# A change to a kernel

A Trainium2 kernel in Tile for eight cores. Each change is traced through the code before it is run; then its result is given, and at the end why.

## The inputs

From the reference program:

~~~python
kernel_name = 'mk_hybrid_d1_jaxref_r8_7d6f32'
~~~

The reference program's inputs, by name, type and shape, before any split over the cores:

~~~text
L0_attn_a_x: bfloat16 [8, 512, 128]
L0_attn_a_gamma: bfloat16 [128]
L0_attn_a_beta: bfloat16 [128]
L0_attn_a_W_in: bfloat16 [128, 512]
L0_attn_a_W_conv: bfloat16 [256, 4]
L0_attn_a_b_conv: bfloat16 [256]
L0_attn_a_W_x: bfloat16 [256, 40]
L0_attn_a_W_dt: bfloat16 [8, 256]
L0_attn_a_b_dt: bfloat16 [256]
L0_attn_a_A_log: bfloat16 [256, 16]
L0_attn_a_Dskip: bfloat16 [256]
L0_attn_a_W_out: bfloat16 [256, 128]
L0_attn_b_W1: bfloat16 [128, 512]
L0_attn_b_b1: bfloat16 [512]
L0_attn_b_W2: bfloat16 [128, 512]
L0_attn_b_b2: bfloat16 [512]
L0_attn_b_Wz: bfloat16 [512, 512]
L0_attn_b_bz: bfloat16 [512]
L0_attn_b_Wh: bfloat16 [512, 512]
L0_attn_b_bh: bfloat16 [512]
L0_attn_b_Wo: bfloat16 [512, 128]
L0_attn_b_bo: bfloat16 [128]
L0_ffn_w_up: bfloat16 [512, 128]
L0_ffn_w_down: bfloat16 [128, 512]
~~~

## The kernel

This version passes the check below.

~~~python
import concourse.bass as bass
import concourse.tile as tile
from concourse import mybir
F32 = mybir.dt.float32
BF16 = mybir.dt.bfloat16
ALU = mybir.AluOpType
ACT = mybir.ActivationFunctionType
X = mybir.AxisListType.X
NCH = 4
N = 16
def input_shard_spec():
    return {"L0_attn_a_x": (("core_a", "core_b", "hbm"), None, None)}
def kernel(tc: tile.TileContext, ins: dict, outs: list) -> None:
    nc = tc.nc
    P = 128
    x_in = ins["L0_attn_a_x"]
    out = outs[0]
    import contextlib
    with contextlib.ExitStack() as es:
        cst = es.enter_context(tc.tile_pool(name="cst", bufs=1))
        wrk = es.enter_context(tc.tile_pool(name="wrk", bufs=2))
        sml = es.enter_context(tc.tile_pool(name="sml", bufs=4))
        drm = es.enter_context(tc.tile_pool(name="drm", bufs=1, space=bass.MemoryType.DRAM))
        psm = es.enter_context(tc.tile_pool(name="psm", bufs=4, space=bass.MemoryType.PSUM))
        psy = es.enter_context(tc.tile_pool(name="psy", bufs=1, space=bass.MemoryType.PSUM))
        psb = es.enter_context(tc.tile_pool(name="psb", bufs=3, space=bass.MemoryType.PSUM))
        every = cst.tile([P, NCH, 8, P], BF16, name="every")
        cc = es.enter_context(
            tc.collective(replica_groups=[list(range(8))], shared_outs=[every[:]], sems=NCH)
        )
        def ps(name, shape=(128, 512), dt=F32):
            return psm.tile(list(shape), dt, tag="mm", name=name)
        def ld(name, shape, src, eng=None, dt=BF16):
            t = cst.tile(list(shape), dt, name=name)
            (eng or nc.sync).dma_start(out=t[:], in_=src)
            return t
        xt = cst.tile([P, NCH, P], BF16, name="xt")
        xsrc = x_in[0].rearrange("(c p) d -> p c d", p=P)
        nc.sync.dma_start(out=xt[:, 0:2], in_=xsrc[:, 0:2])
        win = ld("win", [P, 512], ins["L0_attn_a_W_in"][:, :], nc.scalar)
        wcb = ld("wcb", [P, 1024], ins["L0_attn_a_W_conv"][:, :].rearrange("d k -> (d k)").partition_broadcast(P), nc.scalar)
        nc.sync.dma_start(out=xt[:, 2:4], in_=xsrc[:, 2:4])
        def col(ap):
            return ap.rearrange("(h p) -> p h", p=P)
        gam = ld("gam", [P, 1], ins["L0_attn_a_gamma"].rearrange("(h p) -> p h", p=P))
        bet = ld("bet", [P, 1], ins["L0_attn_a_beta"].rearrange("(h p) -> p h", p=P))
        wx = ld("wx", [P, 2, 40], ins["L0_attn_a_W_x"].rearrange("(h p) f -> p h f", p=P), nc.scalar)
        wdt = ld("wdt", [8, 256], ins["L0_attn_a_W_dt"][:, :])
        bcv = ld("bcv", [P, 2], col(ins["L0_attn_a_b_conv"]))
        bdt = ld("bdt", [P, 2], col(ins["L0_attn_a_b_dt"]))
        alog = ld("alog", [P, 2, N], ins["L0_attn_a_A_log"].rearrange("(h p) n -> p h n", p=P))
        dsk = ld("dsk", [P, 2], col(ins["L0_attn_a_Dskip"]))
        wout = ld("wout", [P, 2, P], ins["L0_attn_a_W_out"].rearrange("(h p) d -> p h d", p=P))
        wup0 = ld("wup0", [P, 4, P], ins["L0_ffn_w_up"].rearrange("(j p) d -> p j d", p=P))
        wdn0 = ld("wdn0", [P, 512], ins["L0_ffn_w_down"][:, :])
        w1 = ld("w1", [P, 512], ins["L0_attn_b_W1"][:, :])
        w2 = ld("w2", [P, 512], ins["L0_attn_b_W2"][:, :])
        wz = ld("wz", [P, 4, 512], ins["L0_attn_b_Wz"].rearrange("(j p) f -> p j f", p=P))
        wh = ld("wh", [P, 4, 512], ins["L0_attn_b_Wh"].rearrange("(j p) f -> p j f", p=P))
        wo = ld("wo", [P, 4, P], ins["L0_attn_b_Wo"].rearrange("(j p) d -> p j d", p=P))
        brow = cst.tile([1, 4 * 512 + 128], BF16, name="brow")
        for i, nm in enumerate(["b1", "b2", "bz", "bh", "bo"]):
            w = 512 if i < 4 else 128
            nc.sync.dma_start(out=brow[:, i * 512 : i * 512 + w], in_=ins["L0_attn_b_" + nm].rearrange("(o f) -> o f", o=1))
        onesq = cst.tile([P, P], BF16, name="onesq")
        nc.gpsimd.memset(onesq[:], 1.0)
        ident = cst.tile([P, P], BF16, name="ident")
        nc.gpsimd.affine_select(
            out=ident[:], in_=onesq[:], pattern=[[-1, P]], compare_op=ALU.is_equal,
            fill=0.0, base=0, channel_multiplier=1,
        )
        onesf = cst.tile([P, P], F32, name="onesf")
        nc.gpsimd.memset(onesf[:], 1.0)
        half = cst.tile([P, 2], F32, name="half")
        nc.gpsimd.memset(half[:], 0.5)
        mhalf = cst.tile([P, 1], F32, name="mhalf")
        nc.gpsimd.memset(mhalf[:], -0.5)
        hT = cst.tile([P, 3 + 512], BF16, name="hT")
        nc.gpsimd.memset(hT[:, 0:3], 0.0)
        gamf = cst.tile([P, 1], F32, name="gamf")
        betf = cst.tile([P, 1], F32, name="betf")
        nc.gpsimd.tensor_copy(gamf[:], gam[:])
        nc.gpsimd.tensor_copy(betf[:], bet[:])
        bcvf = cst.tile([P, 2], F32, name="bcvf")
        bdtf = cst.tile([P, 2], F32, name="bdtf")
        nc.gpsimd.tensor_copy(bcvf[:], bcv[:])
        nc.gpsimd.tensor_copy(bdtf[:], bdt[:])
        mv = cst.tile([P, NCH, 2], F32, name="mv")
        w12 = cst.tile([P, 2, NCH], F32, name="w12")
        r12 = cst.tile([P, 2, NCH], F32, name="r12")
        s0 = cst.tile([P, NCH, P], F32, name="s0")
        EPS = 1e-5
        wc = cst.tile([P, 4, 256], BF16, name="wc")
        def ln_span(s):
            cs = (2 * s, 2 * s + 1)
            for c in cs:
                st = sml.tile([P, 6], F32, name="st", tag="st")
                nc.vector.bn_stats(st[:], xt[:, c, :])
                nc.vector.bn_aggr(mv[:, c, :], st[:])
            sl = slice(2 * s, 2 * s + 2)
            nc.vector.tensor_scalar(w12[:, 0, sl], mv[:, sl, 1], EPS, None, ALU.add)
            nc.vector.tensor_scalar(w12[:, 1, sl], mv[:, sl, 1], 1.0 + EPS, EPS * EPS, ALU.mult, ALU.add)
            lnw = sml.tile([P, 2, 2], F32, name="lnw", tag="lnw")
            nc.scalar.activation(lnw[:], w12[:, :, sl], ACT.Ln)
            nc.scalar.activation(r12[:, :, sl], lnw[:], ACT.Exp, scale=-0.5)
            tp = ps("tp", [P, 2, P], BF16)
            for i, c in enumerate(cs):
                hn = wrk.tile([P, P], BF16, name="hn", tag="hn")
                nc.vector.tensor_scalar(hn[:], xt[:, c, :], mv[:, c, 0:1], r12[:, 1, c : c + 1], ALU.subtract, ALU.mult)
                nc.tensor.transpose(tp[:, i, :], hn[:], ident[:])
            nc.vector.tensor_scalar(
                hT[:, 3 + 256 * s : 3 + 256 * s + 256], tp[:].rearrange("p c t -> p (c t)"), gamf[:, 0:1], betf[:, 0:1],
                ALU.mult, ALU.add,
            )
        u = cst.tile([P, 2, 512], BF16, name="u")
        sz = cst.tile([P, 2, 512], BF16, name="sz")
        dt = cst.tile([P, 2, 512], F32, name="dt")
        dtu = cst.tile([P, 2, 512], BF16, name="dtu")
        ln_span(0)
        nc.vector.tensor_tensor(
            wc[:], win[:, 0:256].unsqueeze(1).to_broadcast([P, 4, 256]),
            wcb[:].rearrange("p (d k) -> p k d", k=4), ALU.mult,
        )
        ln_span(1)
        wxT_ps = ps("wxT_ps", [8, 2, P], BF16)
        for h in range(2):
            nc.tensor.transpose(wxT_ps[:, h, :], wx[:, h, 0:8], ident[:])
        wxT = cst.tile([8, 2, P], BF16, name="wxT")
        nc.vector.tensor_copy(wxT[:], wxT_ps[:])
        wcd = cst.tile([P, 2, 256], BF16, name="wcd")
        wcd_ps = ps("wcd_ps", [P, 2, 256])
        for h in range(2):
            nc.tensor.matmul(wcd_ps[:, h, :], lhsT=wxT[:, h, :], rhs=wdt[:], start=True, stop=True)
        nc.scalar.copy(wcd[:], wcd_ps[:])
        def conv_span(s):
            cv = ps("cv", [P, 2, 256])
            for h in range(2):
                for k in range(4):
                    nc.tensor.matmul(
                        cv[:, h, :], lhsT=wc[:, k, h * P : (h + 1) * P],
                        rhs=hT[:, 256 * s + k : 256 * s + k + 256], start=(k == 0), stop=(k == 3),
                    )
            for h in range(2):
                nc.scalar.activation(u[:, h, 256 * s : 256 * s + 256], cv[:, h, :], ACT.Silu, bias=bcvf[:, h : h + 1])
        def z_span(s):
            zp = ps("zp", [P, 2, 256])
            for h in range(2):
                nc.tensor.matmul(
                    zp[:, h, :], lhsT=win[:, 256 + h * P : 256 + (h + 1) * P],
                    rhs=hT[:, 3 + 256 * s : 3 + 256 * s + 256], start=True, stop=True,
                )
            nc.scalar.activation(sz[:, :, 256 * s : 256 * s + 256], zp[:], ACT.Silu)
        negA = cst.tile([P, 2, N], F32, name="negA")
        def dt_span(s):
            dp = ps("dp", [P, 2, 256])
            sl = slice(256 * s, 256 * s + 256)
            for h in range(2):
                for k in range(2):
                    nc.tensor.matmul(
                        dp[:, h, :], lhsT=wcd[:, k, h * P : (h + 1) * P], rhs=u[:, k, sl], start=(k == 0), stop=(k == 1)
                    )
            xm = wrk.tile([P, 2, 256], F32, name="xm", tag="xm")
            for h in range(2):
                nc.vector.tensor_scalar(xm[:, h, :], dp[:, h, :], bdtf[:, h : h + 1], 40.0, ALU.add, ALU.min)
            nc.scalar.activation(xm[:], xm[:], ACT.Exp)
            nc.scalar.activation(xm[:], xm[:], ACT.Ln, bias=1.0)
            for h in range(2):
                nc.vector.scalar_tensor_tensor(dt[:, h, sl], dp[:, h, :], bdtf[:, h : h + 1], xm[:, h, :], ALU.add, ALU.max)
            nc.vector.tensor_tensor(dtu[:, :, sl], dt[:, :, sl], u[:, :, sl], ALU.mult)
        conv_span(0)
        conv_span(1)
        z_span(0)
        z_span(1)
        ea = sml.tile([P, 2, N], F32, name="ea", tag="ea")
        nc.scalar.activation(ea[:], alog[:], ACT.Exp)
        nc.vector.tensor_scalar(negA[:], ea[:], -1.0, None, ALU.mult)
        dt_span(0)
        cps = ps("cps", [N, 512])
        for k in range(2):
            nc.tensor.matmul(cps[:], lhsT=wx[:, k, 24:40], rhs=u[:, k, :], start=(k == 0), stop=(k == 1))
        cT = cst.tile([N, 512], BF16, name="cT")
        nc.vector.tensor_copy(cT[:], cps[:])
        cdr = drm.tile([NCH, N, P], BF16, name="cdr")
        nc.sync.dma_start(out=cdr[:].rearrange("c n t -> n c t"), in_=cT[:].rearrange("n (c t) -> n c t", c=NCH))
        cbc = cst.tile([P, NCH, N, P], BF16, name="cbc")
        for c in range(NCH):
            nc.sync.dma_start(
                out=cbc[:, c].rearrange("p n t -> p (n t)"),
                in_=cdr[c].rearrange("n t -> (n t)").partition_broadcast(P),
            )
        bps = ps("bps", [P, NCH, N])
        for c in range(NCH):
            for k in range(2):
                nc.tensor.matmul(
                    bps[:, c, :], lhsT=u[:, k, c * P : (c + 1) * P], rhs=wx[:, k, 8:24], start=(k == 0), stop=(k == 1)
                )
        bT = cst.tile([P, NCH, N], BF16, name="bT")
        nc.vector.tensor_copy(bT[:], bps[:])
        diag = cst.tile([P, NCH, N, P], BF16, name="diag")
        def diag_chunk(c):
            nc.gpsimd.affine_select(
                out=diag[:, c], in_=bT[:, c, :].unsqueeze(2).to_broadcast([P, N, P]),
                pattern=[[0, N], [-1, P]], compare_op=ALU.is_equal, fill=0.0, base=0, channel_multiplier=1,
            )
        dtuT = cst.tile([P, NCH, 2, P], BF16, name="dtuT")
        def dtuT_chunk(c):
            tp = ps("tpd", [P, 2, P], BF16)
            for h in range(2):
                nc.tensor.transpose(tp[:, h, :], dtu[:, h, c * P : (c + 1) * P], ident[:])
            nc.vector.tensor_copy(dtuT[:, c], tp[:])
        dA = [[cst.tile([P, 2, N, P], F32, name=f"dA{h}{s}") for s in range(2)] for h in range(2)]
        a0 = cst.tile([P, NCH, 2, N], F32, name="a0")
        def exps(h, s):
            for n in range(N):
                nc.scalar.activation(
                    dA[h][s][:, :, n, :],
                    dt[:, h, 256 * s : 256 * s + 256].rearrange("p (c t) -> p c t", c=2),
                    ACT.Exp, scale=negA[:, h, n : n + 1],
                )
            for i in range(2):
                c = 2 * s + i
                if c > 0:
                    nc.gpsimd.tensor_copy(a0[:, c, h, :], dA[h][s][:, i, :, 0])
                nc.gpsimd.memset(dA[h][s][:, i, :, 0], 0.0)
        diag_chunk(0)
        dtuT_chunk(0)
        for h in range(2):
            exps(h, 0)
        dt_span(1)
        diag_chunk(1)
        dtuT_chunk(1)
        dD = cst.tile([P, 2, P], BF16, name="dD")
        for h in range(2):
            nc.gpsimd.tensor_scalar(dD[:, h, :], ident[:], dsk[:, h : h + 1], None, ALU.mult)
        def ternary(w0, name):
            ab = sml.tile([P, 1], F32, name="ab", tag="ab")
            nc.vector.tensor_reduce(ab[:], w0, axis=X, op=ALU.add, apply_absolute_value=True)
            tot = ps("tot", [P, 1])
            nc.tensor.matmul(tot[:], lhsT=onesf[:], rhs=ab[:], start=True, stop=True)
            thr = sml.tile([P, 2], F32, name="thr", tag="thr")
            nc.vector.tensor_scalar(thr[:, 0:1], tot[:], 0.5 / 65536.0, None, ALU.mult)
            nc.vector.tensor_scalar(thr[:, 1:2], tot[:], -0.5 / 65536.0, None, ALU.mult)
            m1 = wrk.tile([P, 512], BF16, name="m1", tag="m1")
            m2 = wrk.tile([P, 512], BF16, name="m2", tag="m2")
            nc.gpsimd.tensor_scalar(m1[:], w0, thr[:, 0:1], None, ALU.is_gt)
            nc.gpsimd.tensor_scalar(m2[:], w0, thr[:, 1:2], None, ALU.is_lt)
            q = wrk.tile([P, 512], BF16, name="q", tag="q")
            nc.gpsimd.tensor_tensor(q[:], m1[:], m2[:], ALU.subtract)
            tp = ps("tpw", [P, 4, P], BF16)
            for j in range(4):
                nc.tensor.transpose(tp[:, j, :], q[:, j * P : (j + 1) * P], ident[:])
            t = cst.tile([P, 4, P], BF16, name=name)
            nc.vector.tensor_copy(t[:], tp[:])
            return t
        def s0_chunk(c):
            h1 = wrk.tile([P, P], F32, name="h1", tag="h1")
            nc.gpsimd.tensor_scalar(h1[:], xt[:, c, :], mv[:, c, 0:1], r12[:, 0, c : c + 1], ALU.subtract, ALU.mult)
            nc.gpsimd.tensor_tensor(s0[:, c, :], h1[:], xt[:, c, :], ALU.add)
        tmpc = cst.tile([P, NCH, 2, N], BF16, name="tmpc")
        yg = {}
        def mamba(c):
            for h in range(2):
                hs = wrk.tile([P, N, P], BF16, name="hs", tag=f"hs")
                wv = wrk.tile([P, N, P], BF16, name="wv", tag="wv")
                for g in range(4):
                    b = psb.tile([P, 4, P], F32, name="b", tag="b")
                    ns = slice(4 * g, 4 * g + 4)
                    nc.tensor.matmul(
                        b[:], lhsT=dtuT[:, c, h, :], rhs=diag[:, c, ns, :], start=True, stop=(c == 0)
                    )
                    if c > 0:
                        nc.tensor.matmul(b[:, :, 0], lhsT=ident[:], rhs=tmpc[:, c, h, ns], start=False, stop=True)
                    nc.vector.tensor_tensor_scan(
                        hs[:, ns, :].rearrange("p n t -> p (n t)"),
                        dA[h][c // 2][:, c % 2, ns, :].rearrange("p n t -> p (n t)"),
                        b[:].rearrange("p n t -> p (n t)"), 0.0, ALU.mult, ALU.add,
                    )
                    nc.gpsimd.tensor_tensor(wv[:, ns, :], hs[:, ns, :], cbc[:, c, ns, :], ALU.mult)
                if c + 1 < NCH:
                    nc.gpsimd.tensor_tensor(tmpc[:, c + 1, h, :], a0[:, c + 1, h, :], hs[:, :, P - 1], ALU.mult)
                y = psy.tile([P, P], F32, name="y", tag="y")
                nc.tensor.matmul(y[:], lhsT=dD[:, h, :], rhs=u[:, h, c * P : (c + 1) * P], start=True, stop=False)
                for n in range(N):
                    nc.tensor.matmul(y[:], lhsT=ident[:], rhs=wv[:, n, :], start=False, stop=(n == N - 1))
                g_ = wrk.tile([P, P], BF16, name="yg", tag=f"yg{h}")
                nc.vector.tensor_tensor(g_[:], y[:], sz[:, h, c * P : (c + 1) * P], ALU.mult)
                yg[c, h] = g_
        def ln_T(xs, kind, name):
            st = sml.tile([P, 6], F32, name="st", tag="st")
            m = sml.tile([P, 3], F32, name="m3", tag="m3")
            nc.vector.bn_stats(st[:], xs)
            nc.vector.bn_aggr(m[:, 0:2], st[:])
            r = sml.tile([P, 1], F32, name="r", tag="r")
            nc.vector.tensor_scalar(m[:, 2:3], m[:, 1:2], EPS, None, ALU.add)
            if kind == "ln":
                nc.gpsimd.tensor_tensor(r[:], m[:, 2:3], mhalf[:], ALU.pow)
            else:
                sq = sml.tile([P, 2], F32, name="sq", tag="sq")
                nc.gpsimd.tensor_tensor(sq[:], m[:, 1:3], half[:], ALU.pow)
                den = sml.tile([P, 1], F32, name="den", tag="den")
                nc.vector.scalar_tensor_tensor(den[:], sq[:, 1:2], 1e-8, sq[:, 0:1], ALU.mult, ALU.add)
                nc.vector.reciprocal(r[:], den[:])
            xn = wrk.tile([P, P], BF16, name="xn", tag="xn")
            nc.vector.tensor_scalar(xn[:], xs, m[:, 0:1], r[:, 0:1], ALU.subtract, ALU.mult)
            tp = ps("tpx", [P, P], BF16)
            nc.tensor.transpose(tp[:], xn[:], ident[:])
            xT = wrk.tile([P, P], BF16, name="xT", tag="xT")
            nc.vector.tensor_copy(xT[:], tp[:])
            return xT
        def ffn(xs, xo):
            xT = ln_T(xs, "rms", "f")
            up = ps("up", [P, 4, P])
            for j in range(4):
                nc.tensor.matmul(up[:, j, :], lhsT=wupT[:, j, :], rhs=xT[:], start=True, stop=True)
            hf = wrk.tile([P, 4, P], BF16, name="hf", tag="hf")
            nc.scalar.activation(hf[:], up[:], ACT.Gelu)
            sqh = wrk.tile([P, 4, P], BF16, name="sqh", tag="sqh")
            nc.vector.tensor_tensor(sqh[:], hf[:], hf[:], ALU.mult)
            dn = ps("dn", [P, P + 1])
            for j in range(4):
                nc.tensor.matmul(dn[:, 0:P], lhsT=hf[:, j, :], rhs=wdnT[:, j, :], start=(j == 0), stop=(j == 3))
            ss = ps("ss", [P, 1])
            for j in range(4):
                nc.tensor.matmul(ss[:], lhsT=sqh[:, j, :], rhs=onesq[:, 0:1], start=(j == 0), stop=(j == 3))
            s1 = sml.tile([P, 1], F32, name="s1", tag="s1")
            nc.vector.tensor_scalar(s1[:], ss[:], 1.0 / 512.0, None, ALU.mult)
            s2 = sml.tile([P, 1], F32, name="s2", tag="s2")
            nc.gpsimd.tensor_tensor(s2[:], s1[:], half[:, 0:1], ALU.pow)
            s3 = sml.tile([P, 1], F32, name="s3", tag="s3")
            nc.vector.tensor_scalar(s3[:], s2[:], 1e-8, None, ALU.add)
            ri = sml.tile([P, 1], F32, name="ri", tag="ri")
            nc.vector.reciprocal(ri[:], s3[:])
            nc.vector.scalar_tensor_tensor(xo, dn[:, 0:P], ri[:, 0:1], xs, ALU.mult, ALU.add)
        hprev = [None]
        def gru(xs, xo):
            xT = ln_T(xs, "ln", "g")
            act = []
            for i, w in enumerate((w1, w2)):
                p_ = ps("gp", [P, 4, P])
                for j in range(4):
                    nc.tensor.matmul(p_[:, j, :], lhsT=w[:, j * P : (j + 1) * P], rhs=xT[:], start=True, stop=False)
                    nc.tensor.matmul(
                        p_[:, j, :], lhsT=brow[:, i * 512 + j * P : i * 512 + (j + 1) * P], rhs=onesq[0:1, :],
                        start=False, stop=True,
                    )
                a_ = wrk.tile([P, 4, P], BF16, name="ga", tag=f"ga{i}")
                nc.scalar.activation(a_[:], p_[:], ACT.Silu)
                act.append(a_)
            xin, xsk = act
            pz = []
            for i, w in enumerate((wz, wh)):
                p_ = ps("gz", [P, 4, P])
                for j in range(4):
                    for k in range(4):
                        nc.tensor.matmul(
                            p_[:, j, :], lhsT=w[:, k, j * P : (j + 1) * P], rhs=xin[:, k, :], start=(k == 0), stop=False
                        )
                    o = (2 + i) * 512
                    nc.tensor.matmul(
                        p_[:, j, :], lhsT=brow[:, o + j * P : o + (j + 1) * P], rhs=onesq[0:1, :], start=False, stop=True
                    )
                pz.append(p_)
            th = wrk.tile([P, 4, P], BF16, name="th", tag="th")
            nc.scalar.activation(th[:], pz[0][:], ACT.Tanh, scale=0.5)
            av = wrk.tile([P, 4, P], BF16, name="av", tag="av")
            nc.vector.tensor_scalar(av[:], th[:], -0.5, 0.5, ALU.mult, ALU.add)
            bv = wrk.tile([P, 4, P], F32, name="bv", tag="bv")
            nc.vector.scalar_tensor_tensor(bv[:], th[:], 1.0, pz[1][:], ALU.add, ALU.mult)
            hg = wrk.tile([P, 4, P], BF16, name="hg", tag="hg")
            for j in range(4):
                init = 0.0 if hprev[0] is None else hprev[0][:, j, P - 1 : P]
                nc.vector.tensor_tensor_scan(hg[:, j, :], av[:, j, :], bv[:, j, :], init, ALU.mult, ALU.add)
            hprev[0] = hg
            o_ = ps("go", [P, P])
            for j in range(4):
                nc.tensor.matmul(o_[:], lhsT=xsk[:, j, :], rhs=wo[:, j, :], start=(j == 0), stop=False)
            nc.tensor.matmul(o_[:], lhsT=onesq[0:1, :], rhs=brow[:, 2048 : 2048 + P], start=False, stop=False)
            for j in range(4):
                nc.tensor.matmul(o_[:], lhsT=hg[:, j, :], rhs=woh[:, j, :], start=False, stop=(j == 3))
            nc.vector.tensor_tensor(xo, o_[:], xs, ALU.add)
        def post(c):
            o_ = ps("po", [P, P])
            for h in range(2):
                nc.tensor.matmul(o_[:], lhsT=yg[c, h][:], rhs=wout[:, h, :], start=(h == 0), stop=(h == 1))
            x1 = wrk.tile([P, P], F32, name="x1", tag="x1")
            nc.vector.tensor_tensor(x1[:], o_[:], s0[:, c, :], ALU.add)
            x2 = wrk.tile([P, P], F32, name="x2", tag="x2")
            ffn(x1[:], x2[:])
            x3 = wrk.tile([P, P], F32, name="x3", tag="x3")
            gru(x2[:], x3[:])
            x4 = wrk.tile([P, P], BF16, name="x4", tag="x4")
            ffn(x3[:], x4[:])
            inc = cc.remote_dma_broadcast_einops(every[:, c], x4[:], remote_sem=cc.sems[c], repeat="R p f -> S p R f")
            cc.wait_inc(cc.sems[c], inc, acquire=[every[:, c]])
            nc.sync.dma_start(out=out[:, c * P : (c + 1) * P, :].rearrange("r p f -> p r f"), in_=every[:, c])
        mamba(0)
        wupT = ternary(wup0[:].rearrange("p j d -> p (j d)"), "wupT")
        wdnT = ternary(wdn0[:], "wdnT")
        woh = cst.tile([P, 4, P], BF16, name="woh")
        nc.gpsimd.tensor_scalar(woh[:], wo[:], 0.5, None, ALU.mult)
        for h in range(2):
            exps(h, 1)
        for c in range(NCH):
            s0_chunk(c)
        mamba(1)
        diag_chunk(2)
        dtuT_chunk(2)
        post(0)
        mamba(2)
        diag_chunk(3)
        dtuT_chunk(3)
        post(1)
        mamba(3)
        post(2)
        post(3)
~~~

## The check

Each version is built for the chip and then run in the instruction-level simulator with its race detector on. The run must end, and the outputs must be finite and agree with the reference within bounds. A version can fail by a data race, a semaphore race, a deadlock, NaN or inf, wrong values, a read of memory that it has not written, or a refusal by the build. The simulator fills memory that was never written with NaN and refuses most reads of bytes that still belong to an earlier tile. Tile gives a tile its slot at its first write; tiles of one tag take their slots in the order in which the code first writes them, while other ready work may be reordered; a deadlock over slots is found when the kernel is built.

## Change 1, to the kernel above

~~~diff
--- before.py
+++ after.py
@@ -30,6 +30,7 @@
         )
         def ps(name, shape=(128, 512), dt=F32):
             return psm.tile(list(shape), dt, tag="mm", name=name)
+        nc.scalar.preload_act_table_set("natural_log_exp_and_others")
         def ld(name, shape, src, eng=None, dt=BF16):
             t = cst.tile(list(shape), dt, name=name)
             (eng or nc.sync).dma_start(out=t[:], in_=src)
@@ -58,16 +59,21 @@
         wz = ld("wz", [P, 4, 512], ins["L0_attn_b_Wz"].rearrange("(j p) f -> p j f", p=P))
         wh = ld("wh", [P, 4, 512], ins["L0_attn_b_Wh"].rearrange("(j p) f -> p j f", p=P))
         wo = ld("wo", [P, 4, P], ins["L0_attn_b_Wo"].rearrange("(j p) d -> p j d", p=P))
-        brow = cst.tile([1, 4 * 512 + 128], BF16, name="brow")
-        for i, nm in enumerate(["b1", "b2", "bz", "bh", "bo"]):
-            w = 512 if i < 4 else 128
-            nc.sync.dma_start(out=brow[:, i * 512 : i * 512 + w], in_=ins["L0_attn_b_" + nm].rearrange("(o f) -> o f", o=1))
+        brow = cst.tile([4, 4, P], BF16, name="brow")
+        for i, nm in enumerate(["b1", "b2", "bz", "bh"]):
+            nc.sync.dma_start(out=brow[:, i, :], in_=ins["L0_attn_b_" + nm].rearrange("(j f) -> j f", j=4))
+        borow = ld("borow", [1, P], ins["L0_attn_b_bo"].rearrange("(o f) -> o f", o=1))
         onesq = cst.tile([P, P], BF16, name="onesq")
         nc.gpsimd.memset(onesq[:], 1.0)
         ident = cst.tile([P, P], BF16, name="ident")
         nc.gpsimd.affine_select(
             out=ident[:], in_=onesq[:], pattern=[[-1, P]], compare_op=ALU.is_equal,
             fill=0.0, base=0, channel_multiplier=1,
+        )
+        dlt = cst.tile([4, 4, P], BF16, name="dlt")
+        nc.gpsimd.affine_select(
+            out=dlt[:], in_=onesq[0:4, :].unsqueeze(1).to_broadcast([4, 4, P]), pattern=[[-1, 4], [0, P]],
+            compare_op=ALU.is_equal, fill=0.0, base=0, channel_multiplier=1,
         )
         onesf = cst.tile([P, P], F32, name="onesf")
         nc.gpsimd.memset(onesf[:], 1.0)
@@ -85,24 +91,30 @@
         bdtf = cst.tile([P, 2], F32, name="bdtf")
         nc.gpsimd.tensor_copy(bcvf[:], bcv[:])
         nc.gpsimd.tensor_copy(bdtf[:], bdt[:])
+        negA = cst.tile([P, 2, N], F32, name="negA")
         mv = cst.tile([P, NCH, 2], F32, name="mv")
         w12 = cst.tile([P, 2, NCH], F32, name="w12")
         r12 = cst.tile([P, 2, NCH], F32, name="r12")
         s0 = cst.tile([P, NCH, P], F32, name="s0")
         EPS = 1e-5
         wc = cst.tile([P, 4, 256], BF16, name="wc")
+        st0 = cst.tile([P, NCH, 6], F32, name="st0")
+        e2 = cst.tile([P, 2, 2], F32, name="e2")
         def ln_span(s):
             cs = (2 * s, 2 * s + 1)
             for c in cs:
-                st = sml.tile([P, 6], F32, name="st", tag="st")
-                nc.vector.bn_stats(st[:], xt[:, c, :])
-                nc.vector.bn_aggr(mv[:, c, :], st[:])
+                nc.vector.bn_stats(st0[:, c, :], xt[:, c, :])
+            for c in cs:
+                nc.vector.bn_aggr(mv[:, c, :], st0[:, c, :])
             sl = slice(2 * s, 2 * s + 2)
-            nc.vector.tensor_scalar(w12[:, 0, sl], mv[:, sl, 1], EPS, None, ALU.add)
             nc.vector.tensor_scalar(w12[:, 1, sl], mv[:, sl, 1], 1.0 + EPS, EPS * EPS, ALU.mult, ALU.add)
-            lnw = sml.tile([P, 2, 2], F32, name="lnw", tag="lnw")
-            nc.scalar.activation(lnw[:], w12[:, :, sl], ACT.Ln)
-            nc.scalar.activation(r12[:, :, sl], lnw[:], ACT.Exp, scale=-0.5)
+            if s == 0:
+                lnw = sml.tile([P, 2], F32, name="lnw", tag="lnw")
+                nc.scalar.activation(lnw[:], w12[:, 1, sl], ACT.Ln)
+                nc.scalar.activation(r12[:, 1, sl], lnw[:], ACT.Exp, scale=-0.5)
+                nc.scalar.preload_act_table_set("silu_and_others")
+            else:
+                nc.gpsimd.tensor_tensor(r12[:, 1, sl], w12[:, 1, sl], mhalf[:].to_broadcast([P, 2]), ALU.pow)
             tp = ps("tp", [P, 2, P], BF16)
             for i, c in enumerate(cs):
                 hn = wrk.tile([P, P], BF16, name="hn", tag="hn")
@@ -114,13 +126,26 @@
             )
         u = cst.tile([P, 2, 512], BF16, name="u")
         sz = cst.tile([P, 2, 512], BF16, name="sz")
-        dt = cst.tile([P, 2, 512], F32, name="dt")
+        dt = cst.tile([P, 2, 512], BF16, name="dt")
         dtu = cst.tile([P, 2, 512], BF16, name="dtu")
+        ea = sml.tile([P, 2, N], F32, name="ea", tag="ea")
+        nc.scalar.activation(ea[:], alog[:], ACT.Exp)
+        nc.gpsimd.tensor_scalar(negA[:], ea[:], -1.0, None, ALU.mult)
+        dgA = cst.tile([P, 2 * N, P], BF16, name="dgA")
+        nc.gpsimd.affine_select(
+            out=dgA[:], in_=negA[:].rearrange("p h n -> p (h n)").unsqueeze(2).to_broadcast([P, 2 * N, P]),
+            pattern=[[0, 2 * N], [-1, P]], compare_op=ALU.is_equal, fill=0.0, base=0, channel_multiplier=1,
+        )
+        dA = [[cst.tile([P, N, P], F32, name=f"dA{h}{c}") for c in range(NCH)] for h in range(2)]
+        for c in range(NCH):
+            for h in range(2):
+                nc.gpsimd.memset(dA[h][c][:, :, 0], 0.0)
         ln_span(0)
-        nc.vector.tensor_tensor(
-            wc[:], win[:, 0:256].unsqueeze(1).to_broadcast([P, 4, 256]),
-            wcb[:].rearrange("p (d k) -> p k d", k=4), ALU.mult,
-        )
+        for h, eng in ((0, nc.vector), (1, nc.gpsimd)):
+            eng.tensor_tensor(
+                wc[:, :, h * P : (h + 1) * P], win[:, h * P : (h + 1) * P].unsqueeze(1).to_broadcast([P, 4, P]),
+                wcb[:, h * 512 : (h + 1) * 512].rearrange("p (d k) -> p k d", k=4), ALU.mult,
+            )
         ln_span(1)
         wxT_ps = ps("wxT_ps", [8, 2, P], BF16)
         for h in range(2):
@@ -150,7 +175,6 @@
                     rhs=hT[:, 3 + 256 * s : 3 + 256 * s + 256], start=True, stop=True,
                 )
             nc.scalar.activation(sz[:, :, 256 * s : 256 * s + 256], zp[:], ACT.Silu)
-        negA = cst.tile([P, 2, N], F32, name="negA")
         def dt_span(s):
             dp = ps("dp", [P, 2, 256])
             sl = slice(256 * s, 256 * s + 256)
@@ -171,9 +195,7 @@
         conv_span(1)
         z_span(0)
         z_span(1)
-        ea = sml.tile([P, 2, N], F32, name="ea", tag="ea")
-        nc.scalar.activation(ea[:], alog[:], ACT.Exp)
-        nc.vector.tensor_scalar(negA[:], ea[:], -1.0, None, ALU.mult)
+        nc.scalar.preload_act_table_set("natural_log_exp_and_others")
         dt_span(0)
         cps = ps("cps", [N, 512])
         for k in range(2):
@@ -207,31 +229,34 @@
             tp = ps("tpd", [P, 2, P], BF16)
             for h in range(2):
                 nc.tensor.transpose(tp[:, h, :], dtu[:, h, c * P : (c + 1) * P], ident[:])
-            nc.vector.tensor_copy(dtuT[:, c], tp[:])
-        dA = [[cst.tile([P, 2, N, P], F32, name=f"dA{h}{s}") for s in range(2)] for h in range(2)]
+            (nc.vector.tensor_copy if c == 0 else nc.scalar.copy)(dtuT[:, c], tp[:])
         a0 = cst.tile([P, NCH, 2, N], F32, name="a0")
-        def exps(h, s):
-            for n in range(N):
-                nc.scalar.activation(
-                    dA[h][s][:, :, n, :],
-                    dt[:, h, 256 * s : 256 * s + 256].rearrange("p (c t) -> p c t", c=2),
-                    ACT.Exp, scale=negA[:, h, n : n + 1],
+        def exps(c):
+            for h in range(2):
+                for g in range(4):
+                    e = ps("e", [P, 4, P])
+                    for i in range(4):
+                        nc.tensor.matmul(
+                            e[:, i, :], lhsT=dgA[:, h * N + 4 * g + i, :], rhs=dt[:, h, c * P : (c + 1) * P],
+                            start=True, stop=True,
+                        )
+                    last[0] = nc.scalar.activation(dA[h][c][:, 4 * g : 4 * g + 4, 1:], e[:, :, 1:], ACT.Exp)
+        def a0s():
+            ar = sml.tile([P, 3, 2, N], F32, name="ar", tag="ar")
+            for i in range(3):
+                nc.gpsimd.tensor_tensor(
+                    ar[:, i], negA[:], dt[:, :, (i + 1) * P : (i + 1) * P + 1].to_broadcast([P, 2, N]), ALU.mult
                 )
-            for i in range(2):
-                c = 2 * s + i
-                if c > 0:
-                    nc.gpsimd.tensor_copy(a0[:, c, h, :], dA[h][s][:, i, :, 0])
-                nc.gpsimd.memset(dA[h][s][:, i, :, 0], 0.0)
+            nc.scalar.activation(a0[:, 1:NCH], ar[:], ACT.Exp)
+        last = [None]
         diag_chunk(0)
         dtuT_chunk(0)
-        for h in range(2):
-            exps(h, 0)
-        dt_span(1)
-        diag_chunk(1)
-        dtuT_chunk(1)
+        exps(0)
         dD = cst.tile([P, 2, P], BF16, name="dD")
-        for h in range(2):
-            nc.gpsimd.tensor_scalar(dD[:, h, :], ident[:], dsk[:, h : h + 1], None, ALU.mult)
+        nc.gpsimd.affine_select(
+            out=dD[:], in_=dsk[:].unsqueeze(2).to_broadcast([P, 2, P]),
+            pattern=[[0, 2], [-1, P]], compare_op=ALU.is_equal, fill=0.0, base=0, channel_multiplier=1,
+        )
         def ternary(w0, name):
             ab = sml.tile([P, 1], F32, name="ab", tag="ab")
             nc.vector.tensor_reduce(ab[:], w0, axis=X, op=ALU.add, apply_absolute_value=True)
@@ -240,22 +265,27 @@
             thr = sml.tile([P, 2], F32, name="thr", tag="thr")
             nc.vector.tensor_scalar(thr[:, 0:1], tot[:], 0.5 / 65536.0, None, ALU.mult)
             nc.vector.tensor_scalar(thr[:, 1:2], tot[:], -0.5 / 65536.0, None, ALU.mult)
-            m1 = wrk.tile([P, 512], BF16, name="m1", tag="m1")
             m2 = wrk.tile([P, 512], BF16, name="m2", tag="m2")
-            nc.gpsimd.tensor_scalar(m1[:], w0, thr[:, 0:1], None, ALU.is_gt)
-            nc.gpsimd.tensor_scalar(m2[:], w0, thr[:, 1:2], None, ALU.is_lt)
             q = wrk.tile([P, 512], BF16, name="q", tag="q")
-            nc.gpsimd.tensor_tensor(q[:], m1[:], m2[:], ALU.subtract)
+            nc.vector.tensor_scalar(m2[:], w0, thr[:, 1:2], None, ALU.is_lt)
+            nc.vector.scalar_tensor_tensor(q[:], w0, thr[:, 0:1], m2[:], ALU.is_gt, ALU.subtract)
             tp = ps("tpw", [P, 4, P], BF16)
             for j in range(4):
                 nc.tensor.transpose(tp[:, j, :], q[:, j * P : (j + 1) * P], ident[:])
             t = cst.tile([P, 4, P], BF16, name=name)
-            nc.vector.tensor_copy(t[:], tp[:])
+            nc.scalar.copy(t[:], tp[:])
             return t
-        def s0_chunk(c):
-            h1 = wrk.tile([P, P], F32, name="h1", tag="h1")
-            nc.gpsimd.tensor_scalar(h1[:], xt[:, c, :], mv[:, c, 0:1], r12[:, 0, c : c + 1], ALU.subtract, ALU.mult)
-            nc.gpsimd.tensor_tensor(s0[:, c, :], h1[:], xt[:, c, :], ALU.add)
+        sc1 = cst.tile([P, 2, NCH], F32, name="sc1")
+        def s0_all():
+            nc.gpsimd.tensor_scalar(w12[:, 0, :], mv[:, :, 1], EPS, None, ALU.add)
+            nc.gpsimd.tensor_tensor(r12[:, 0, :], w12[:, 0, :], mhalf[:].to_broadcast([P, NCH]), ALU.pow)
+            nc.gpsimd.tensor_scalar(sc1[:, 0, :], r12[:, 0, :], 1.0, None, ALU.add)
+            nc.gpsimd.tensor_scalar(sc1[:, 1, :], r12[:, 0, :], -1.0, None, ALU.mult)
+            nc.gpsimd.tensor_tensor(sc1[:, 1, :], sc1[:, 1, :], mv[:, :, 0], ALU.mult)
+            for c in range(NCH):
+                nc.scalar.activation(
+                    s0[:, c, :], xt[:, c, :], ACT.Identity, scale=sc1[:, 0, c : c + 1], bias=sc1[:, 1, c : c + 1]
+                )
         tmpc = cst.tile([P, NCH, 2, N], BF16, name="tmpc")
         yg = {}
         def mamba(c):
@@ -272,10 +302,11 @@
                         nc.tensor.matmul(b[:, :, 0], lhsT=ident[:], rhs=tmpc[:, c, h, ns], start=False, stop=True)
                     nc.vector.tensor_tensor_scan(
                         hs[:, ns, :].rearrange("p n t -> p (n t)"),
-                        dA[h][c // 2][:, c % 2, ns, :].rearrange("p n t -> p (n t)"),
+                        dA[h][c][:, ns, :].rearrange("p n t -> p (n t)"),
                         b[:].rearrange("p n t -> p (n t)"), 0.0, ALU.mult, ALU.add,
                     )
-                    nc.gpsimd.tensor_tensor(wv[:, ns, :], hs[:, ns, :], cbc[:, c, ns, :], ALU.mult)
+                    eng = nc.vector if (h == 1 and g == 3) else nc.gpsimd
+                    eng.tensor_tensor(wv[:, ns, :], hs[:, ns, :], cbc[:, c, ns, :], ALU.mult)
                 if c + 1 < NCH:
                     nc.gpsimd.tensor_tensor(tmpc[:, c + 1, h, :], a0[:, c + 1, h, :], hs[:, :, P - 1], ALU.mult)
                 y = psy.tile([P, P], F32, name="y", tag="y")
@@ -305,7 +336,7 @@
             tp = ps("tpx", [P, P], BF16)
             nc.tensor.transpose(tp[:], xn[:], ident[:])
             xT = wrk.tile([P, P], BF16, name="xT", tag="xT")
-            nc.vector.tensor_copy(xT[:], tp[:])
+            nc.scalar.copy(xT[:], tp[:])
             return xT
         def ffn(xs, xo):
             xT = ln_T(xs, "rms", "f")
@@ -313,7 +344,8 @@
             for j in range(4):
                 nc.tensor.matmul(up[:, j, :], lhsT=wupT[:, j, :], rhs=xT[:], start=True, stop=True)
             hf = wrk.tile([P, 4, P], BF16, name="hf", tag="hf")
-            nc.scalar.activation(hf[:], up[:], ACT.Gelu)
+            gi = nc.scalar.activation(hf[:], up[:], ACT.Gelu)
+            tc.add_manual_dep(gi.ins, last[0].ins.name, mybir.DependencyInfo(mybir.DependencyClass.NoSync, mybir.DependencyReason.DATA), reason="tables")
             sqh = wrk.tile([P, 4, P], BF16, name="sqh", tag="sqh")
             nc.vector.tensor_tensor(sqh[:], hf[:], hf[:], ALU.mult)
             dn = ps("dn", [P, P + 1])
@@ -334,34 +366,37 @@
         hprev = [None]
         def gru(xs, xo):
             xT = ln_T(xs, "ln", "g")
-            act = []
-            for i, w in enumerate((w1, w2)):
+            def bias(p_, i):
+                nc.tensor.matmul(
+                    p_[:].rearrange("p j t -> p (j t)"), lhsT=brow[:, i, :], rhs=dlt[:].rearrange("k j t -> k (j t)"),
+                    start=True, stop=False, skip_group_check=True,
+                )
+            def proj(i, w, nm):
                 p_ = ps("gp", [P, 4, P])
+                bias(p_, i)
                 for j in range(4):
-                    nc.tensor.matmul(p_[:, j, :], lhsT=w[:, j * P : (j + 1) * P], rhs=xT[:], start=True, stop=False)
                     nc.tensor.matmul(
-                        p_[:, j, :], lhsT=brow[:, i * 512 + j * P : i * 512 + (j + 1) * P], rhs=onesq[0:1, :],
-                        start=False, stop=True,
+                        p_[:, j, :], lhsT=w[:, j * P : (j + 1) * P], rhs=xT[:], start=False, stop=True, skip_group_check=True
                     )
                 a_ = wrk.tile([P, 4, P], BF16, name="ga", tag=f"ga{i}")
                 nc.scalar.activation(a_[:], p_[:], ACT.Silu)
-                act.append(a_)
-            xin, xsk = act
+                return a_
+            xin = proj(0, w1, "xin")
             pz = []
+            th = wrk.tile([P, 4, P], BF16, name="th", tag="th")
             for i, w in enumerate((wz, wh)):
                 p_ = ps("gz", [P, 4, P])
+                bias(p_, 2 + i)
                 for j in range(4):
                     for k in range(4):
                         nc.tensor.matmul(
-                            p_[:, j, :], lhsT=w[:, k, j * P : (j + 1) * P], rhs=xin[:, k, :], start=(k == 0), stop=False
+                            p_[:, j, :], lhsT=w[:, k, j * P : (j + 1) * P], rhs=xin[:, k, :], start=False, stop=(k == 3),
+                            skip_group_check=True,
                         )
-                    o = (2 + i) * 512
-                    nc.tensor.matmul(
-                        p_[:, j, :], lhsT=brow[:, o + j * P : o + (j + 1) * P], rhs=onesq[0:1, :], start=False, stop=True
-                    )
                 pz.append(p_)
-            th = wrk.tile([P, 4, P], BF16, name="th", tag="th")
-            nc.scalar.activation(th[:], pz[0][:], ACT.Tanh, scale=0.5)
+                if i == 0:
+                    nc.scalar.activation(th[:], p_[:], ACT.Tanh, scale=0.5)
+            xsk = proj(1, w2, "xsk")
             av = wrk.tile([P, 4, P], BF16, name="av", tag="av")
             nc.vector.tensor_scalar(av[:], th[:], -0.5, 0.5, ALU.mult, ALU.add)
             bv = wrk.tile([P, 4, P], F32, name="bv", tag="bv")
@@ -374,7 +409,7 @@
             o_ = ps("go", [P, P])
             for j in range(4):
                 nc.tensor.matmul(o_[:], lhsT=xsk[:, j, :], rhs=wo[:, j, :], start=(j == 0), stop=False)
-            nc.tensor.matmul(o_[:], lhsT=onesq[0:1, :], rhs=brow[:, 2048 : 2048 + P], start=False, stop=False)
+            nc.tensor.matmul(o_[:], lhsT=onesq[0:1, :], rhs=borow[:], start=False, stop=False)
             for j in range(4):
                 nc.tensor.matmul(o_[:], lhsT=hg[:, j, :], rhs=woh[:, j, :], start=False, stop=(j == 3))
             nc.vector.tensor_tensor(xo, o_[:], xs, ALU.add)
@@ -394,21 +429,22 @@
             cc.wait_inc(cc.sems[c], inc, acquire=[every[:, c]])
             nc.sync.dma_start(out=out[:, c * P : (c + 1) * P, :].rearrange("r p f -> p r f"), in_=every[:, c])
         mamba(0)
+        dt_span(1)
+        a0s()
+        exps(1)
+        for c in range(1, NCH):
+            diag_chunk(c)
+            dtuT_chunk(c)
         wupT = ternary(wup0[:].rearrange("p j d -> p (j d)"), "wupT")
         wdnT = ternary(wdn0[:], "wdnT")
         woh = cst.tile([P, 4, P], BF16, name="woh")
-        nc.gpsimd.tensor_scalar(woh[:], wo[:], 0.5, None, ALU.mult)
-        for h in range(2):
-            exps(h, 1)
-        for c in range(NCH):
-            s0_chunk(c)
+        nc.scalar.mul(woh[:], wo[:], 0.5)
+        s0_all()
+        exps(2)
+        exps(3)
         mamba(1)
-        diag_chunk(2)
-        dtuT_chunk(2)
         post(0)
         mamba(2)
-        diag_chunk(3)
-        dtuT_chunk(3)
         post(1)
         mamba(3)
         post(2)
~~~

### Trace

1. The diff in order.
 - Two ACT table preloads; `brow` becomes [4,4,P], with new `borow` and `dlt`.
 - `negA` moves earlier; `st0` and `e2` are added; `ln_span` uses Ln/Exp for span 0 and Pool `pow` for span 1.
 - `dt` becomes BF16; new `dgA`; `dA` becomes eight [P,16,128] tiles whose column 0 is zeroed early.
 - `wc` is split over two engines.
 - `exps(c)` goes through PE into tag "mm"; `a0` moves into a new `a0s()`.
 - `dD` by `affine_select`; `ternary` on Vector; `s0_all` replaces `s0_chunk`.
 - `mamba` indexes `dA[h][c]`, with one `wv` product on Vector; some copies move to ACT.
 - A NoSync edge on Gelu; the `gru` biases come from one K=4 matmul.
 - The tail calls are reordered: `mamba(0)`, then `dt_span(1)`, `a0s()`, `exps(1)`, later `exps(2)`, `exps(3)`.

2. Bias matmul. `brow[j,i,m]` holds b_i[128j+m]. `dlt` has pattern `[[-1, 4], [0, P]]` with multiplier 1, so it is 1 where partition k equals j. The product at column (j,t) is `brow[j,i,m]`, which is right for j=0, 1 and 3. Does `start=True` over the bank harm the later groups? It is the only start there and comes first. The Trainium skill's PSUM page says that later matmuls without `first_mm` add where the bit is set, and the bias set all 512 columns. Closed.

3. `ln_span`. `st0[:, c, :]` is written for both chunks before `bn_aggr`. Span 1: `w12[:, 1, 2:4]` is raised to -0.5 against `mhalf` broadcast to [P,2], giving two values per partition. `r12[:, 0]` is no longer set here; its only reader is now `s0_all`, which writes it first from `mv`. The scale is r+1 and the bias -r·mean, so the result equals (x-m)r+x. Closed.

4. `wc` split: for h=1, `wcb[:, 512:1024]` rearranged gives d=128..255, which matches `win[:, 128:256]`. Both halves are written before `conv_span`. Closed.

5. `exps`. `dgA` row h·16+n is a diagonal of `negA[:,h,n]`, so `e[m,i,t]` = negA[m]·dt[m,t]. Four outputs of 512 bytes fill one 2 KiB bank. Each start clears bits, not data, and none of the four accumulates further. For g=0 the Exp writes n=0..3, for g=3 n=12..15, columns 1..127. Column 0 comes from `nc.gpsimd.memset(dA[h][c][:, :, 0], 0.0)`. All bytes the scan reads are covered for every c. BF16 `dt` costs about 2^-9 relative in the exponent, which is small.

6. Slots of "mm" (4). In `gru`, `gp` is freed by Silu, `gz` 0 by Tanh, `gz` 1 is held until `bv`, and the second `gp` is freed by Silu; in traced order at most three are live. `exps` frees each `e` after its Exp. PSUM stays 4+1+3 = 8 banks. The Gelu edge names `last[0]`, the last Exp of `exps(3)`, traced earlier on the same engine. No cycle appears.

7. Space in bytes per partition. Large cst tiles:
 - `every` 8192, `xt` 1024, `win` 1024, `wcb` 2048;
 - `wx`, `wdt`, `wout` 1184;
 - `wup0`, `wdn0`, `w1`, `w2`, `wo` 5120; `wz`, `wh` 8192;
 - `brow`, `borow`, `dlt` 2304; `onesq`, `ident`, `onesf`, `hT` 2080;
 - `s0`, `wc`, `u`, `sz`, `dt`, `dtu` 12288; `wxT`, `wcd`, `cT` 2560;
 - `cbc`, `diag` 32768; `dtuT` 2048; `dA` 65536; `dgA` 8192;
 - `a0`, `dD`, `tmpc`, ternary results, `woh` 4352.
 These sum to 158912. Small cst tiles add about 900, wrk 2·24064 = 48128, and sml about 3600, giving near 211,540. The skill's SBUF page gives about 208 KiB usable, about 212,800. It fits by roughly 1.2 KiB, leaving a margin for doubt.

8. `a0`: who writes it before its first read? The removed block held `nc.gpsimd.tensor_copy(a0[:, c, h, :], dA[h][s][:, i, :, 0])`, and `exps(h, 0)` ran it for c=1 ahead of `mamba(0)`. Now the only writer is `nc.scalar.activation(a0[:, 1:NCH], ar[:], ACT.Exp)` inside `a0s()`. `exps(0)` contains no `a0` access.
 The tail reads `mamba(0)`, `dt_span(1)`, `a0s()`. Inside `mamba(0)`, c+1 = 1 < 4, so `nc.gpsimd.tensor_tensor(tmpc[:, c + 1, h, :], a0[:, c + 1, h, :], hs[:, :, P - 1], ALU.mult)` reads `a0[:, 1, 0, :]` and then `a0[:, 1, 1, :]`.
 In code order that read precedes every write of `a0`. Dependencies follow traced order, so the later Exp is placed behind this read and cannot feed it. A tile gets its slot at its first write, and at this read there has been none.
 For c=1 and c=2 the reads of `a0[:, 2]` and `a0[:, 3]` come after `a0s()` and are sound; c=3 reads none. The fault is certain for chunk 1.

9. Remaining places. `dD`: pattern `[[0, 2], [-1, P]]` puts `dsk` on the diagonal. `q` = (w0 > thr0) − m2 equals the earlier difference. The Vector `wv` share covers n=12..15 of h=1, disjoint from Pool's. Pool touches no PSUM in any new line. `e2` is never accessed.

10. Weighing. The space total is tight but fits as summed. The read of `a0[:, 1]` in `mamba(0)` is certain on every schedule and is the first fault met. Any NaN in `tmpc[:, 1]`, and from there in the scan, would only follow from it. The forecast is a read of memory that was never written.

Verdict before the run: it reads memory that it has not written, or goes out of bounds (chance of passing: 3 in 100).

### Result

The version read memory that it had not written, or went out of bounds.

~~~text
concourse.bass_interp.WorkerFailure: Worker process crashed during simulation: 1 (exit code 1), 2 (exit code 1), 3 (exit code 1), 4 (exit code 1), 5 (exit code 1), 6 (exit code 1), 7 (exit code 1), 8 (exit code 1)
Worker 1 raised RuntimeError: Attempt to read data for sbuf tensor a0_332 (id: 73) accessed memory that's uninitialized
(The other workers' errors are in this exception's `raised`, and on stderr.)
~~~

## Trying a fix

Step 8 found this fault: `a0_332` in the message is the tile `a0`. `mamba(0)` reads its chunk 1 before `a0s()`, its only writer. The repair must supply `a0[:, 1]` first, and `a0s()` itself needs `dt_span(1)`, so both calls go ahead of `mamba(0)`.

~~~diff
--- before.py
+++ after.py
@@ -429,7 +429,7 @@
             cc.wait_inc(cc.sems[c], inc, acquire=[every[:, c]])
             nc.sync.dma_start(out=out[:, c * P : (c + 1) * P, :].rearrange("r p f -> p r f"), in_=every[:, c])
-        mamba(0)
         dt_span(1)
         a0s()
+        mamba(0)
         exps(1)
         for c in range(1, NCH):
~~~

`dt_span(0)` and `dt_span(1)` now fill columns 128, 256 and 384 of `dt` before `a0s()` reads them, and its Exp writes `a0[:, 1:NCH]` before any `mamba` call reads it. No tile is added, so the space total stays. The slot `dp` takes in tag "mm" is freed by its Vector readers, which wait for nothing in `mamba(0)`. The remaining risk is a second fault that the first one hid, such as the values with BF16 `dt` and `dgA` or a race in the new bias matmuls. Chance of passing: 88 in 100.

The patched version passed the check.

The run confirms that tracing `a0s()` before `mamba(0)` removes the uninitialized read, and that no second fault stops the check; the patched version was not run on a chip. The patch cures the fault. It gives up tracing `mamba(0)` ahead of `dt_span(1)`. Chunk 1 needs only `dt` column 128, from `dt_span(0)`, so writing it separately, ahead of `mamba(0)`, would be another place to mend.

## Why change 1 failed

The deciding rule, write before read in traced order, comes from the code and the message. Before the change, the Pool copy in `exps(h, 0)` protected these lines. A chip would be harmed too: `tmpc[:, 1]` would be the last column of `hs` times whatever bytes lay there, and the matmul adds it to column 0 of chunk 1's `b`.

The trace in hindsight. Step 8 decided it, and the patched version bears it out. Two steps are false. Step 1 counts "Two ACT table preloads"; the diff adds three calls, two for `natural_log_exp_and_others` and one for `silu_and_others`, which does not touch the verdict. Step 7 says "wrk 2·24064 = 48128"; the wrk tags sum to 24576 bytes (`hn` 256, `xm` 2048, `m2` and `q` 2048, `hs` and `wv` 8192, `yg0` and `yg1` 512, `xn`, `xT` and `x4` 768, `hf` and `sqh` 2048, `x1` to `x3` 1536, `ga0` and `ga1` 2048, `th`, `av` and `hg` 3072, `bv` 2048), hence 49152 doubled. The margin shrinks by 1024 bytes, but the failing version already reached simulation, so the space doubt is settled.

To carry over. When a change moves the writes of a persistent tile into a new helper, find every read of that tile and check that the helper is called, in traced order, before the first one, including reads for the next chunk (`c + 1`).
